# A change to a kernel

A Trainium2 kernel in raw Bass. Each change is traced through the code before it is run; then its result is given, and at the end why.

## The inputs

From the reference program:

~~~python
kernel_name = 'mk_prb_d1_jaxref_r4_610d8c'
~~~

The reference program's inputs, by name, type and shape:

~~~text
L0_attn_x: float32 [1, 2048, 512]
L0_attn_Wq: float32 [512, 512]
L0_attn_Wkv: float32 [512, 256]
L0_attn_Wo: float32 [512, 512]
L0_attn_bo: float32 [512]
L0_ffn_gate_W_packed: int32 [4096, 256]
L0_ffn_gate_scales: float32 [4096, 16]
L0_ffn_up_W_packed: int32 [4096, 256]
L0_ffn_up_scales: float32 [4096, 16]
L0_ffn_down_W_packed: int32 [512, 2048]
L0_ffn_down_scales: float32 [512, 128]
~~~

## The kernel

This version passes the check below. Parts that the changes do not touch are left out, as marked.

~~~python
import math
from collections import namedtuple
from contextlib import ExitStack
import numpy as np
import concourse.bass as bass
from concourse import mybir
F32 = mybir.dt.float32
F32R = mybir.dt.float32r
F16 = mybir.dt.float16
BF16 = mybir.dt.bfloat16
I32 = mybir.dt.int32
ALU = mybir.AluOpType
# ... lines 13 to 15 left out
P = 128
T, C = 2048, 512
HEADS, KVH, HD = 16, 4, 32
# ... lines 19 to 22 left out
KT = C // P
CH = 512
NCH = T // CH
TPC = CH // P
NT = T // P
# ... lines 28 to 33 left out
AUG = 8
# ... lines 35 to 45 left out
VPARTS = 4
TURN = 32
PSHIFT = 15 * math.log(2)
BLOCKS = [(TPC * c + i, m) for c in range(NCH) for i in range(TPC) for m in range(c + 1)]
NBLK = len(BLOCKS)
TILE_END = [sum(t <= tile for t, _ in BLOCKS) for tile in range(NT)]
# ... lines 52 to 54 left out
NPART = len(PARTS)
PART_OF = {n: PARTS.index((t, m // 2)) for n, (t, m) in enumerate(BLOCKS)}
# ... lines 57 to 64 left out
def row_block(t, j, low):
    a, count = j // (2 * TPC), part_columns(PARTS.index((t, j // (2 * TPC)))) // P
    return 2 * ROOM[t] + 4 * TPC * a + j % (2 * TPC) + (count if low else 0)
# ... lines 68 to 78 stand in the diff
    def put(table, at, what):
        at -= LEAD
        table[at if at >= 0 else at + SLOTS].append((int(at < 0), what))
# ... lines 82 to 85 left out
    for p, (t, a) in enumerate(PARTS):
        at = TILE_START[t] + t // TPC + PART_LAG[t // TPC][a]
        put(tables.part_at, at, p)
        put(tables.turn_at, at + TURN_LAG, p)
        if p in LAST_PART:
            put(tables.values_at, at + VALUES_LAG, t // 2)
            if t // 2 % 2:
                put(tables.copy_at, at + VALUES_LAG + 1, t // TPC)
    return tables
PLAN = plan()
DECODE_FROM = (8, 18, 28)
DECODE_AT = {s + step: (m, step) for m, s in enumerate(DECODE_FROM) for step in range(5)}
ROWS_HI_AT = {s + 5: m for m, s in enumerate(DECODE_FROM)}
# ... lines 99 to 106 stand in the diff
ROW_SUMS_AT, LAST_SUMS_AT = 3, 45
ADD_PARTS_AT, NORMALISE_AT, BIAS_AT = (5, 7, 9), 32, 11
OUTPUT_HI_AT, OUTPUT_LO_AT = 38, 39
# ... lines 110 to 126 left out
def build(nc, x, Wq, Wkv, Wo, bo, packed, scales, augq, augk, out):
    x_d = x.rearrange("b t c -> (b t) c")
    out_d = out.rearrange("b t c -> (b t) c")
    q_s = nc.dram_tensor("q_parts", [2, HEADS * HD, T], F32, kind="Internal").ap()
    k_s = nc.dram_tensor("k_parts", [2, KVH * HD, T], F32, kind="Internal").ap()
    v_s = nc.dram_tensor("v_parts", [KVH, P, NT, 4 * HD], F16, kind="Internal").ap()
    aug_s = nc.dram_tensor("aug_rows", [HEADS * AUG, T], F32, kind="Internal").ap()
    r_s = nc.dram_tensor("l_recips", [2, T], F32, kind="Internal").ap()
    o_s = nc.dram_tensor("o_heads", [2, HEADS, HD, T], F16, kind="Internal").ap()
    os_s = nc.dram_tensor("column_scales", [2, C], F32, kind="Internal").ap()
    w_s = nc.dram_tensor("wo_tops", [P], F32, kind="Internal").ap()
    with ExitStack() as ctx:
        def sb(name, shape, dt, c=ctx):
            return c.enter_context(nc.sbuf_tensor(name, shape, dt))
        def sem(name):
            return ctx.enter_context(nc.semaphore(name))
# ... lines 143 to 150 stand in the diff
        lacc = [sb(f"lacc{b}", [P, NT, NCH], F32) for b in range(2)]
        lsum = sb("lsum", [P, NT], F32)
        lrec = sb("lrec", [P, TURN], F32)
        lturn = sb("lturn", [P, TURN], F32)
        oscale = sb("oscale", [P, KT], F32)
        vscale = sb("vscale", [P, 1], F32)
        oback = sb("oback", [P, 1], F32)
# ... lines 158 to 164 left out
        rb_in = sem("rb_in")
        osum_done = sem("osum_done")
        on_done = sem("on_done")
        ohi_done = sem("ohi_done")
        olo_done = sem("olo_done")
        os_done = sem("os_done")
        os_out = sem("os_out")
        with ExitStack() as work:
            def tile(name, shape, dt):
                return sb(name, shape, dt, work)
            raw = [tile(f"raw{m}", [P, WORDS], I32) for m in range(3)]
            dec = tile("dec", [P, 2, WORDS], I32)
            wf = tile("wf", [P, 2 * WORDS], F32)
# ... lines 178 to 191 stand in the diff
            cur_done = sem("cur_done")
            wf_done = sem("wf_done")
            rowhi_done = sem("rowhi_done")
            rowlo_done = sem("rowlo_done")
            w_in = [sem(f"w_turned{m}") for m in range(3)]
            preamble(nc, locals())
# ... lines 198 to 205 stand in the diff
                       "exp_done", "r_out", "rb_in"))
    def row_sums(dve, h):
        dve.wait_ge(exp_done, after((h + 1) * NBLK))
# ... lines 209 to 219 left out
    def store_recips(sp, h):
        sp.wait_ge(rturn_done, h + 1)
        for b in range(P // TURN):
            sp.dma_start(r_s[h % 2].rearrange("(t b i) -> b t i", b=P // TURN, i=TURN)[b],
# ... lines 224 to 233 stand in the diff
            pool.wait_ge(o_out, 16 * VPARTS * NCH * (h + 1))
        else:
            pool.wait_ge(osum_done, (VPARTS - 1) * h + step)
# ... lines 237 to 245 stand in the diff
    def output_lo(pool, h):
        pool.wait_ge(ohi_done, h + 1)
        nc.gpsimd.tensor_tensor(onl[h % 2], o3[h % 2][:, 0, :], onh[h % 2], ALU.subtract).then_inc(olo_done, 1)
    return onh, onl, row_sums, store_recips, spread_recips, add_parts, normalise, output_hi, output_lo
def weight_steps(nc, e):
    packed, sc = e["packed"], e["sc"]
# ... lines 252 to 254 left out
    hi_rows = [t[:].bitcast(F16) for t in raw]
    HALVES = (1, 1, 2)
    def load_raw(sp, m, g):
        if m < 2:
            src = packed[m].rearrange("(g a p) w -> g p a w", a=2, p=P)[bass.ds(g, 1)]
# ... lines 260 to 262 left out
        for a in range(2):
            src = packed[2].rearrange("(k p) (g a w) -> g a p k w", p=P, a=2, w=GROUP // 4)[bass.ds(g, 1), a]
            sp.dma_start(raw[m][:].rearrange("p (a k w) -> p a k w", a=2, k=KT)[:, a],
                         src.rearrange("o p k w -> (o p) k w")).then_inc(raw_in[m], 16)
    def decode_step(dve, m, step, g, before):
# ... lines 268 to 280 left out
        if step >= 3:
# ... lines 282 to 286 left out
            codes = dec[:, b].bitcast(F16).rearrange("p (s j two) -> p s j two", j=BLOCK // 2, two=2)[:, :, :, 0]
            nc.vector.tensor_tensor(
                wf[:].rearrange("p (s j two) -> p s j two", j=BLOCK // 2, two=2)[:, :, :, b], codes,
                sc[m][:, bass.ds(g, 1), :].rearrange("p o s -> p (o s)").unsqueeze(2).broadcast_to([P, SB, BLOCK // 2]),
# ... lines 291 to 297 left out
    def turn_rows(sp, m, before, b, lo_row):
        for done, rows, dst in ((rowhi_done, hi_rows[m], wh[b]), (rowlo_done, lo_row, wl[b])):
            sp.wait_ge(done, before * 3 + m + 1)
            sp.dma_start_transpose(dst[:, m].rearrange("p a (k n) -> p (a k) n", n=P), rows).then_inc(w_in[m], 16)
    return load_raw, decode_step, rows_hi, rows_lo, turn_rows
def storing_steps(e):
    v_s, os_s, wh, acc, v_out, os_out = (e[n] for n in ("v_s", "os_s", "wh", "acc", "v_out", "os_out"))
    q_s, k_s, aug_s, qst, kst, p_out, q_in, k_in, k_last = (
        e[n] for n in ("q_s", "k_s", "aug_s", "qst", "kst", "p_out", "q_in", "k_in", "k_last"))
    vt = wh[1][:, 0:2].rearrange("p m a n -> p (m a n)").rearrange("p (j g a d) -> p j g a d", j=TPC, g=KVH, a=4)
    orows = acc[:, NT - 1, OROWS_AT:OROWS_AT + P]
# ... lines 309 to 312 left out
    def store_scales(sp):
        sp.dma_start(os_s.rearrange("r (k p) -> (r k) p", p=P), orows[0:2 * KT]).then_inc(os_out, 16)
    def first_head(sp, c):
        cols = slice(c * CH, (c + 1) * CH)
        sp.wait_ge(p_out[0], 32 * (c + 1))
# ... lines 318 to 323 stand in the diff
            sp.dma_start(qst[at:at + HD, c, :].bitcast(F32), q_s[part, 0:HD, cols]).then_inc(q_in[c], 16)
    return vt, orows, store_values, store_scales, first_head
# ... lines 326 to 333 stand in the diff
    k_in, q_in, p_out, v_out, cur_done = (e[n] for n in ("k_in", "q_in", "p_out", "v_out", "cur_done"))
    with ExitStack() as ctx:
        def sb(name, shape, dt):
# ... lines 337 to 342 stand in the diff
        augs = acc[:, 2 * TPC:2 * TPC + KT, :].rearrange("p k n -> p (k n)")
        augk_in = [t.rearrange("p (c n) -> p c n", n=CH) for t in (dec[:].rearrange("p a w -> p (a w)").bitcast(F32), wf[:])]
        wkv = xl[:, :, (NCH - 1) * CH:].bitcast(F32)
        xt = [[sb(f"xt{part}{i}", [P, KT, CH], F32R) for i in range(2)] for part in range(2)]
        wq = [sb(f"wq{part}", [P, KT, C], F32R) for part in range(2)]
        wkvs = [sb(f"wkvs{part}", [P, KT, 2 * KVH * HD], F32R)[:] for part in range(2)]
        ph = [o3[0][:, i, :].bitcast(F32R) for i in range(2)]
        pl = [o3[0][:, 2, :].bitcast(F32R), wl[1][:, 0].rearrange("p a n -> p (a n)").bitcast(F32R)]
        vsum = wh[1][:, 2].rearrange("p a n -> p (a n)").bitcast(F32)
        vt, orows, store_values, _, first_head = storing_steps(e)
        small, used = acc[:, NT - 1, :], [0]
        def table(*dims):
            size = int(np.prod(dims))
            at = small[:, used[0]:used[0] + size]
            used[0] += size
            return at.rearrange("p (a b) -> p a b", a=dims[0]) if len(dims) == 2 else at
# ... lines 359 to 388 left out
        pool_step = sem("pool_step")
# ... lines 390 to 431 left out
        with nc.Block() as block:
            @block.sync
            def _(sp):
# ... lines 435 to 444 left out
                for h in range(2):
                    rows = slice(h * TPC // 2, (h + 1) * TPC // 2)
# ... lines 447 to 463 left out
                for c in range(NCH):
                    cols = slice(c * CH, (c + 1) * CH)
                    if c + 2 < NCH:
                        load_x(c + 2)
                    for j in range(NPROJ):
                        n = NPROJ * c + j
                        dst = k_s if j == 0 else q_s
                        rows = slice(0, P) if j == 0 else slice((j - 1) * P, j * P)
                        sp.wait_ge(part_lo, n + 1)
                        sp.dma_start(dst[0, rows, cols], ph[n % 2].bitcast(F32)).then_inc(p_out[j], 16)
                        sp.dma_start(dst[1, rows, cols], pl[n % 2].bitcast(F32)).then_inc(p_out[j], 16)
# ... lines 475 to 478 left out
                        if (c, j) == (1, 0):
                            sp.wait_ge(augq_done, NCH)
                            sp.dma_start(aug_s, augs).then_inc(aug_out, 16)
# ... lines 482 to 489 left out
            def _(pool):
                def normalise(c):
                    pool.wait_ge(rs_done, c + 1)
                    for j in range(POOL_TILES, TPC):
                        last = nc.gpsimd.tensor_scalar(xin[c % 2][:, j, :], xin[c % 2][:, j, :], mv[:, j, 0:1],
# ... lines 495 to 505 stand in the diff
                nc.gpsimd.memset(qst[0:HD, :, :].bitcast(F32), 0.0).then_inc(cleared, 1)
                pool.wait_ge(kv_hi, 1)
# ... lines 508 to 514 left out
                nc.gpsimd.memset(kst[0:HD, :].bitcast(F32), 0.0).then_inc(cleared, 1)
                pool.wait_ge(augk_loaded, 32)
                pool.wait_ge(cleared, CLEARED)
                for c in range(NCH):
                    nc.gpsimd.tensor_scalar(kst[0:AUG, c * CH:(c + 1) * CH], augk_in[c // 2][0:AUG, c % 2], 1.0,
# ... lines 520 to 531 left out
            def _(pe):
# ... lines 533 to 575 left out
                for c in range(NCH):
# ... lines 577 to 589 left out
                    if c == NCH - 1:
                        pe.wait_ge(os_done, 1)
                        pe.wait_ge(xl_done, KT * NCH)
                        nc.tensor.transpose(turn[0][0:2 * KT, 0:P], oboth, ident[:]).then_inc(os_turned, 1)
                        turn_v(c)
            @block.scalar
            def _(act):
# ... lines 597 to 607 left out
                def values_hi(c):
# ... lines 609 to 613 left out
                    nc.scalar.activation(vt[:, :, :, 0, :], vps[:].rearrange("p (j g d) -> p j g d", j=TPC, g=KVH),
                                         ACT.Copy, scale=vscale[:, 0:1]).then_inc(v_hi, 1)
# ... lines 616 to 624 left out
                for k in range(KT):
                    act.wait_ge(xtlo_done, k + 1)
                    nc.scalar.activation(xh[:, k, 0:CH], first_ps[k][:], ACT.Copy, scale=XS).then_inc(xh_done, 1)
# ... lines 628 to 653 left out
            def _(dve):
# ... lines 655 to 721 left out
                def scale_tables():
                    rows = big[0].rearrange("p (g a) -> p g a", a=2)
# ... lines 724 to 734 left out
                    nc.vector.tensor_scalar(oboth[:, KT:].bitcast(I32), oscale[:].bitcast(I32), -1.0, float(254 << 23),
                                            ALU.mult, ALU.add).then_inc(os_done, 1)
                    nc.vector.tensor_copy(cur[0][:], tab[:, 0, :]).then_inc(cur_done, 1)
# ... lines 738 to 758 left out
                def value_scale():
# ... lines 760 to 765 left out
                    nc.vector.tensor_scalar(oback[:], vall, 1 / VS, None, ALU.mult).then_inc(vscale_done, 1)
# ... lines 767 to 805 left out
                values_lo(NCH - 1)
def main_loop(nc, e):
    q_s, k_s, v_s, aug_s, o_s, os_s, w_s, lacc = (
# ... lines 809 to 816 stand in the diff
        e[n] for n in ("Wo", "o_out", "on_out", "osum_done", "on_done", "ohi_done", "olo_done", "os_out", "lsum_done",
                       "exp_done"))
    k_in, k_last, v_in, q_in, p_out, v_out, cur_done, wf_done, rowlo_done, w_in = (
        e[n] for n in ("k_in", "k_last", "v_in", "q_in", "p_out", "v_out", "cur_done", "wf_done", "rowlo_done", "w_in"))
    with ExitStack() as ctx:
        def sb(name, shape, dt):
            return ctx.enter_context(nc.sbuf_tensor(name, shape, dt))
        def bank(name):
            return ctx.enter_context(nc.psum_tensor(name, [P, CH], F32))
        def sem(name):
            return ctx.enter_context(nc.semaphore(name))
        gl = [sb(f"gl{a}", [P, CH], F32) for a in range(2)]
# ... lines 829 to 844 stand in the diff
        s_ring = (s0_ps, s1_ps, s2_ps, s3_ps)
        y_ps = (s0_ps, s1_ps, o_ps, s2_ps, down_ps, gate_ps, up_ps, s3_ps)
        LAST = HEADS - 1
        column_inv, bias, bias_row = (o3[1][:, k, :] for k in range(3))
        lo_rows = [o[:, 1, :].bitcast(F16) for o in o3]
# ... lines 850 to 852 left out
        freed = [t[:].rearrange("p k t -> p (k t)") for t in (xh, xl)]
        quarters = [xh[:, :, k * CH:(k + 1) * CH] for k in range(NCH)]
# ... lines 855 to 857 left out
        pairs = ([t[0][:, 2] for t in (wh, wl)], [t[:].bitcast(F16).rearrange("p (g n) -> p g n", g=2) for t in raw[0:2]])
# ... lines 859 to 862 left out
        wmost, wleast, wtop, wbest, wscale, yback = (
            sc[0][:, k, 0:width] for k, width in enumerate((KVH, KVH, 1, 1, 1, 1)))
        wall = sc[1][:, 0:P // SB, :].rearrange("p a b -> p (a b)")
# ... lines 866 to 877 left out
        set_up = sem("set_up")
        block_done = sem("block_done")
# ... lines 880 to 882 left out
        turned = [sem(f"pair_turned{i}") for i in range(PH)]
# ... lines 884 to 903 left out
        base_done = sem("base_done")
        y_done = sem("y_done")
        y_read = sem("y_read")
# ... lines 907 to 913 stand in the diff
        def load_full(eng, c):
            cols = slice(c * CH, (c + 1) * CH)
            for part in range(2):
                for g0, g1 in ((0, 2), (2, FULL)) if c == 1 else ((0, FULL),):
                    dst = pairs[part][g0 // 2] if c == 1 else whole[c][part]
                    eng.dma_start(dst[:, 0:g1 - g0, :], o_s[part, g0 * REP:g1 * REP, :, cols]
                                  .rearrange("(g r) d t -> (r d) g t", r=REP)).then_inc(o_in[c], 16)
        def load_rest(eng, c):
            cols = slice(c * CH, (c + 1) * CH)
            for part in range(2):
                eng.dma_start(out_part(part, c, FULL)[0:(REP - 1) * HD], o_s[part, FULL * REP:LAST, :, cols]
                              .rearrange("r d t -> (r d) t")).then_inc(o_in[c], 16)
        def load_last(eng, part, src):
            for c in range(NCH):
                eng.dma_start(out_part(part, c, KVH - 1)[(REP - 1) * HD:], src[c * HD:(c + 1) * HD, :]
                              ).then_inc(last_in[c], 16)
        def load_x(eng, c):
            tiles = TPC // len(xr[c])
            for k, part in enumerate(xr[c]):
                at = c * CH + k * tiles * P
                eng.dma_start(part, x_d[at:at + tiles * P, :].rearrange("(j p) h -> p j h", p=P)).then_inc(x_back[c], 16)
        def loop(eng, body):
            body(-1, 1, range(SLOTS - LEAD, SLOTS))
            for i in range(HEADS):
                body(i, i % 2, range(SLOTS + 2))
        def items(table, i, s):
            return [(i + ahead, what) for ahead, what in table[s] if 0 <= i + ahead < HEADS]
        SEEDED = (gelu_done, prod_done, exp_done, oraw_done, plo_done, il_done, down_done, square_done)
        def since(base, k, ring):
            return base + max(k - ring + 1, 0)
        GU = 2 * NCH
        ND = NCH * TPC
        with nc.Block() as block:
            @block.sync
            def _(sp):
                def load_k(i):
                    sp.wait_ge(block_done, i * NBLK)
                    for part, at in ((0, HD), (0, 2 * HD), (1, 3 * HD)):
                        sp.dma_start(kst[at:at + HD, :].bitcast(F32), k_s[part, bass.ds(i // REP * HD, HD), :]
                                     ).then_inc(k_in, 16)
                def load_v(i):
                    sp.wait_ge(values_done, i * UNITS)
                    for part in range(2):
                        sp.dma_start(vst[:, :, part * HD:(part + 1) * HD],
# ... lines 958 to 967 stand in the diff
                store_values(sp, NCH - 1)
                store_scales(sp)
# ... lines 970 to 974 left out
                def turn(h, p):
# ... lines 976 to 981 left out
                    at = row_block(t, 2 * TPC * a, False)
                    sp.dma_start_transpose(pt[:, at:at + 2 * count, :], pair[n % PH][:, 0:2 * count * P]
                                           ).then_inc(turned[n % PH], 16)
                def body(i, par, slots):
                    for s in slots:
# ... lines 987 to 990 left out
                        if s == LOAD_V_AT and i and i % REP == 0:
# ... lines 992 to 998 left out
                                gather_o(h, c)
                        if i and s == STORE_RECIPS_AT:
# ... lines 1001 to 1009 stand in the diff
                                m = TURN_ROWS_AT[s]
                                sp.wait_ge((gate_done, up_done, down_done)[m], after(i * ND) if m == 2 else i * GU)
                                turn_rows(sp, m, i + 1, 1 - par, lo_rows[1 - par])
                            if s in LOAD_RAW_AT and i + 2 < HEADS:
# ... lines 1014 to 1016 left out
                        if i == LAST:
                            if s == LOAD_EARLY_AT:
                                load_early()
                            if s == LOAD_FULL_AT:
                                sp.wait_ge(gate_done, LAST * GU + GU // 2)
                                sp.wait_ge(up_done, LAST * GU + GU // 2)
                                sp.wait_ge(on_out, 32 * (HEADS - REP))
# ... lines 1024 to 1031 left out
                def first_raw():
# ... lines 1033 to 1035 left out
                    sp.wait_ge(os_out, 16)
                    for row, src in ((column_inv, os_s[1]), (bias, bo)):
                        sp.dma_start(row, src.rearrange("(o n) -> o n", o=1).broadcast_to([P, C])).then_inc(bias_in, 16)
                def gather_o(h, c):
# ... lines 1040 to 1044 left out
                    for part in range(VPARTS):
                        sp.dma_start(o3[h % 2][c * HD:(c + 1) * HD, part, :],
                                     oraw[part * HD:(part + 1) * HD, :]).then_inc(o_out, 16)
# ... lines 1048 to 1051 left out
                def load_early():
                    sp.wait_ge(wf_done, 6 * HEADS)
                    sp.wait_ge(rowlo_done, 3 * HEADS)
                    for turned in w_in:
                        sp.wait_ge(turned, 16 * W_DMAS * HEADS)
                    for g in range(KVH):
                        sp.dma_start(wo[g], Wo.rearrange("(r g d) n -> g r d n", r=REP, g=KVH)[g]).then_inc(wo_in, 16)
                    sp.dma_start(column, os_s[0].rearrange("(o n) -> o n", o=1).broadcast_to([P, C])).then_inc(column_in, 16)
                def spread_tops():
# ... lines 1061 to 1063 left out
                    sp.dma_start(wall, w_s.rearrange("(o n) -> o n", o=1).broadcast_to([P, P])).then_inc(wall_in, 16)
# ... lines 1065 to 1070 left out
                sp.wait_ge(olo_done, HEADS)
                load_last(sp, 1, onl[LAST % 2])
                for n in range(NT):
                    sp.wait_ge(y_read, n + 1)
                    sp.dma_start(out_d[n * P:(n + 1) * P, :], acc[:, n, :]).then_inc(out_done, 16)
# ... lines 1076 to 1078 left out
            def _(pe):
# ... lines 1080 to 1096 left out
                def body(i, par, slots):
                    def mlp(s, half):
# ... lines 1099 to 1106 left out
                        for q in range(6 * part + 3 * half, 6 * part + 3 * half + 3):
# ... lines 1108 to 1113 left out
                            rhs = (xh, xh, xl)[term][:, k, w * CH:(w + 1) * CH]
# ... lines 1115 to 1117 left out
                    def block(h, n):
                        t, m = BLOCKS[n]
                        c, i4, g = t // TPC, t % TPC, h * NBLK + n
                        if n == 0:
                            pe.wait_ge(k_in, K_FIRST + h // REP * 48)
# ... lines 1123 to 1133 stand in the diff
                        if u == 0:
                            pe.wait_ge(v_in, (h // REP + 1) * 32)
                        for n in range(max(last - PH + 1, 0), last + 1):
                            pe.wait_ge(turned[n % PH], 16 * (n // PH + 1))
                        if u % 2 == 0:
                            pe.wait_ge(oraw_done, after(h * NCH + u // 2))
                        todo = []
                        for j in range(2 * u + 2):
                            for low, of in ((False, 0), (False, 1), (True, 0)):
                                at = row_block(2 * u + 1, j, low)
                                first = row_block(2 * u, j, low) if j <= 2 * u else at
# ... lines 1145 to 1151 stand in the diff
                            mm = nc.tensor.matmul(dst if tok else dst.rearrange("p (a n) -> p a n", a=2), lhs, rhs,
                                                  start=k < VPARTS, stop=k + VPARTS >= len(todo), skip_group_check=True)
                        mm.then_inc(values_done, 1)
# ... lines 1155 to 1165 left out
                def project(n, groups):
                    c, t = n // TPC, n % TPC
                    for g in groups:
                        for q, (part, rhs) in enumerate(((0, woh), (0, wol), (1, woh))):
                            mm = nc.tensor.matmul(y_ps[n % len(y_ps)][:], out_part(part, c, g)[:, t * P:(t + 1) * P],
# ... lines 1171 to 1177 stand in the diff
                pe.wait_ge(wo_lo, KVH)
                pe.wait_ge(o_in[0], 16 * FULL_DMAS[0])
                pe.wait_ge(exp_done, after(HEADS * NBLK))
                project(0, first)
                project(1, first)
                pe.wait_ge(gelu_done, after(HEADS * GU))
                pe.wait_ge(prod_done, after(HEADS * GU))
                for t in range(TPC):
                    for half in range(2):
                        down(HEADS * NCH - 1, t, half, (down_ps, gate_ps, up_ps, s3_ps)[t])
                pe.wait_ge(oraw_done, after(HEADS * NCH))
# ... lines 1189 to 1191 left out
                for t in range(TPC):
                    pe.wait_ge(acc_done, after((HEADS * NCH - 1) * TPC + t + 1))
# ... lines 1194 to 1202 left out
            def _(act):
                def body(i, par, slots):
# ... lines 1205 to 1215 left out
                    def exp(h, n):
                        t, m = BLOCKS[n]
                        p, cols = h * NPART + PART_OF[n], columns(t, m)
                        act.wait_ge(shift_done, h * NT + t + 1)
                        if p >= PR:
                            act.wait_ge(plo_done, after(p + 1 - PR))
                        if n == 0 and h >= 2:
                            act.wait_ge(lsum_done, h - 1)
                        at = m % 2 * CH
# ... lines 1225 to 1227 left out
                    def part_hi(h, p):
                        n, cols = h * NPART + p, part_columns(p)
                        act.wait_ge(exp_done, after(h * NBLK + max(k for k in PART_OF if PART_OF[k] == p) + 1))
                        if n >= PH:
                            act.wait_ge(turned[n % PH], 16 * (n // PH))
                        nc.scalar.activation(pair[n % PH][:, 0:cols], p32[n % PR][:, 0:cols], ACT.Copy).then_inc(phi_done, 1)
                    def o_copy(h, c):
                        act.wait_ge(values_done, h * UNITS + 2 * c + 2)
                        if h * NCH + c:
                            act.wait_ge(o_out, (h * NCH + c) * 16 * VPARTS)
# ... lines 1238 to 1257 left out
                def wo_high(g):
                    if g == 0:
                        act.wait_ge(wscale_done, 1)
# ... lines 1261 to 1267 stand in the diff
                    load_rest(act, c)
                act.wait_ge(il_done, after(HEADS * GU))
                load_x(act, 1)
                act.wait_ge(up_done, HEADS * GU)
# ... lines 1272 to 1274 left out
                act.wait_ge(ohi_done, HEADS)
                load_last(act, 0, onh[LAST % 2])
                act.wait_ge(values_done, HEADS * UNITS)
# ... lines 1278 to 1282 left out
            def _(dve):
                def accumulate(n, bank):
                    dve.wait_ge(down_done, after(n + 1))
                    dve.wait_ge(acc_done, after(n))
                    before = acc[:, n % NT, :] if n >= NT else bias_row
                    nc.vector.tensor_tensor(acc[:, n % NT, :], bank[:], before, ALU.add).then_inc(acc_done, 1)
                def body(i, par, slots):
                    nxt = (i + 1) % HEADS
# ... lines 1291 to 1313 left out
                    def best(h, n):
                        t, m = BLOCKS[n]
                        c, tile, cols = t // TPC, h * NT + t, columns(t, m)
                        bank = s_ring[n % len(s_ring)]
                        dve.wait_ge(block_done, h * NBLK + n + 1)
                        if m == 0 and tile >= 2:
                            dve.wait_ge(shift_done, tile - 1)
                        if m < c:
                            nc.vector.tensor_reduce(mxp[t % 2][:, m:m + 1], bank[:, 0:cols], AX.X, ALU.max).then_inc(red_done, 1)
# ... lines 1323 to 1326 left out
                    def negate(h, n):
# ... lines 1328 to 1331 left out
                        dve.wait_ge(red_done, h * NBLK + n + 1)
# ... lines 1333 to 1337 left out
                        if tile >= len(shift):
                            before = tile - len(shift)
                            dve.wait_ge(exp_done, after(before // NT * NBLK + TILE_END[before % NT]))
# ... lines 1341 to 1386 left out
                def wo_max(g):
                    dve.wait_ge(wo_in, 16 * KVH)
                    if g == 0:
                        dve.wait_ge(wf_done, 6 * HEADS)
# ... lines 1391 to 1397 left out
                def wo_scale():
# ... lines 1399 to 1408 left out
                    nc.vector.tensor_scalar(yback, wbest, oback[:, 0:1], 1 / OS, ALU.mult, ALU.mult).then_inc(wstep, 1)
# ... lines 1410 to 1416 left out
                def scale_sums(c):
                    part = acc[:, c * TPC:(c + 1) * TPC, :]
                    dve.wait_ge(acc_done, after((HEADS - 1) * NT + (c + 1) * TPC))
                    if c == 0:
                        dve.wait_ge(column_in, 16)
                    nc.vector.tensor_tensor(part, part, column.unsqueeze(1).broadcast_to([P, TPC, C]), ALU.mult
                                            ).then_inc(scaled, 1)
                def add_x(c):
                    dve.wait_ge(scaled, c + 1)
                    dve.wait_ge(x_back[c], 16 * len(xr[c]))
                    tiles = TPC // len(xr[c])
                    for k, x in enumerate(xr[c]):
# ... lines 1429 to 1441 stand in the diff
                for t in range(TPC):
                    accumulate((HEADS * NCH - 1) * TPC + t, (down_ps, gate_ps, up_ps, s3_ps)[t])
# ... lines 1444 to 1446 left out
                for n in range(NT):
# ... lines 1448 to 1451 left out
                    nc.vector.scalar_tensor_tensor(acc[:, n, :], y_ps[n % len(y_ps)][:], yback, acc[:, n, :],
                                                   ALU.mult, ALU.add).then_inc(y_read, 1)
            @block.gpsimd
            def _(pool):
                def body(i, par, slots):
                    def part_lo(h, p):
                        n, cols = h * NPART + p, part_columns(p)
                        pool.wait_ge(phi_done, n + 1)
                        nc.gpsimd.tensor_tensor(pair[n % PH][:, cols:2 * cols], p32[n % PR][:, 0:cols],
                                                pair[n % PH][:, 0:cols], ALU.subtract).then_inc(plo_done, 1)
# ... lines 1462 to 1468 left out
                    for s in slots:
# ... lines 1470 to 1486 left out
                        if s in ROWS_LO_AT and i < LAST:
                            m = ROWS_LO_AT[s]
                            if i:
                                pool.wait_ge(osum_done, (VPARTS - 1) * i)
# ... lines 1491 to 1503 left out
def _alibi_rows():
    start = 2.0 ** (-2.0 ** (-(np.log2(HEADS) - 3.0)))
    pos = np.arange(T, dtype=np.float64)
    rows = np.zeros((HEADS, AUG, T))
# ... lines 1508 to 1513 left out
        rows[i, 2], rows[i, 3] = hi, lo
        rows[i, 4] = _round12(a)
        rows[i, 5] = a - rows[i, 4]
        rows[i, 6] = _round12(c)
        rows[i, 7] = c - rows[i, 6]
# ... lines 1519 to 1540 left out
~~~

## The check

Each version is built for the chip and then run in the instruction-level simulator with its race detector on. The run must end, and the outputs must be finite and agree with the reference within bounds. A version can fail by a data race, a semaphore race, a deadlock, NaN or inf, wrong values, a read of memory that it has not written, or a refusal by the build. The simulator fills memory that was never written with NaN and refuses most reads of bytes that still belong to an earlier tile.

## Change 1, to the kernel above

~~~diff
--- before.py
+++ after.py
@@ -68,11 +68,11 @@
 def units_in_room(t):
     near = [ROOM[t] < ROOM[o % NT] + o % NT + 1 and ROOM[o % NT] < ROOM[t] + t + 1 for o in range(t - NT, t // 2 * 2)]
     return [o // 2 for o, hit in zip(range(t - NT, t // 2 * 2), near) if hit]
-LEAD = 6
+LEAD = 8
 TILE_START = tuple(range(4)) + (4, 6, 8, 10) + (12, 16, 19, 23) + (26, 31, 36, 41)
 EXP_LAG = ((1,), (1, 1), (1, 1, 2), (1, 1, 2, 3))
 PART_LAG = ((2,), (2,), (2, 3), (2, 3))
-TURN_LAG, VALUES_LAG = 2, 6
+TURN_LAG, VALUES_LAG = 2, 8
 Plan = namedtuple("Plan", "block_at exp_at part_at turn_at values_at copy_at")
 def plan():
     tables = Plan(*([[] for _ in range(SLOTS + 2)] for _ in Plan._fields))
@@ -99,8 +99,8 @@
 ROWS_LO_AT = {s + 6: m for m, s in enumerate(DECODE_FROM)}
 TURN_ROWS_AT = {s + 8: m for m, s in enumerate(DECODE_FROM)}
 LOAD_RAW_AT = {s + 11: m for m, s in enumerate(DECODE_FROM)}
-LOAD_Q_AT = {2: 0, 9: 1, 21: 2, 40: 3}
-LOAD_K_AT, LOAD_V_AT = 39, 0
+LOAD_Q_AT = {0: (0, 2), 6: (0, 3), 20: (1, 0), 37: (1, 1)}
+LOAD_K_AT, LOAD_V_AT = 37, 0
 GATHER_AT = {1: 3, 7: 0, 15: 1, 30: 2}
 STORE_RECIPS_AT, SPREAD_RECIPS_AT, STORE_ON_AT = 5, 11, 42
 LOAD_EARLY_AT, LOAD_FULL_AT, SPREAD_TOPS_AT, LOAD_X_AT = 12, 25, 27, 41
@@ -143,8 +143,7 @@
         xh = sb("xh", [P, KT, T], F16)
         xl = sb("xl", [P, KT, T], F16)
         acc = sb("acc", [P, NT, C], F32)
-        ident = sb("ident", [P, P], F32)
-        mask_ts = sb("mask_ts", [P, P], BF16)
+        mask_row = sb("mask_row", [P, CH], BF16)
         sc = [sb(f"sc{m}", [P, NG, SB], F32) for m in range(3)]
         tab = sb("tab", [P, NG, 6], F32)
         o3 = [sb(f"o3_{b}", [P, VPARTS, CH], F32) for b in range(2)]
@@ -178,14 +177,14 @@
             wh = [tile(f"wh{b}", [P, 3, 2, C], F16) for b in range(2)]
             wl = [tile(f"wl{b}", [P, 3, 2, C], F16) for b in range(2)]
             cur = [tile(f"cur{b}", [P, 6], F32) for b in range(2)]
-            qst = tile("qst", [P, NCH, CH], F32R)
+            qst = tile("qst", [P, 2, CH], F32R)
             kst = tile("kst", [P, T], F32R)
             vst = tile("vst", [P, NT, 2 * HD], F16)
             raw_in = [sem(f"raw_in{m}") for m in range(3)]
             k_in = sem("k_in")
             k_last = sem("k_last")
             v_in = sem("v_in")
-            q_in = [sem(f"q_in{c}") for c in range(NCH)]
+            q_in = [sem(f"q_in{c}") for c in range(2)]
             p_out = [sem(f"p_out{j}") for j in range(1 + KVH)]
             v_out = sem("v_out")
             dec_step = sem("dec_step")
@@ -198,8 +197,9 @@
             main_loop(nc, locals())
 def after(signals):
     return signals + 1
-def output_steps(nc, e, rb):
+def output_steps(nc, e):
     o3, lacc, lsum, lrec, lturn, r_s = (e[n] for n in ("o3", "lacc", "lsum", "lrec", "lturn", "r_s"))
+    rb = [o[:, 2:4, CH // 2:] for o in o3]
     onh, onl = ([o[:, part, 0:CH // 2].bitcast(F16) for o in o3] for part in (2, 3))
     o_out, on_out, recip_done, rturn_done, lsum_done, osum_done, on_done, ohi_done, olo_done, exp_done, r_out, rb_in = (
         e[n] for n in ("o_out", "on_out", "recip_done", "rturn_done", "lsum_done", "osum_done", "on_done", "ohi_done", "olo_done",
@@ -224,10 +224,11 @@
                          lturn[b * TURN:b * TURN + NT, :]).then_inc(r_out, 16)
     def spread_recips(sp, h):
         sp.wait_ge(r_out, 16 * (P // TURN) * (h + 1))
-        if h:
-            sp.wait_ge(on_done, h)
-        sp.dma_start(rb[:], r_s[h % 2].rearrange("(c o t) -> c o t", o=1, t=CH).broadcast_to([NCH, HD, CH])
-                     ).then_inc(rb_in, 16)
+        sp.wait_ge(osum_done, (VPARTS - 1) * (h + 1))
+        for c in range(NCH):
+            sp.dma_start(rb[h % 2][c * HD:(c + 1) * HD],
+                         r_s[h % 2, c * CH:(c + 1) * CH].rearrange("(o a t) -> o a t", o=1, a=2).broadcast_to([HD, 2, CH // 2])
+                         ).then_inc(rb_in, 16)
     def add_parts(pool, h, step):
         o = o3[h % 2]
         if step == 0:
@@ -237,9 +238,9 @@
         nc.gpsimd.tensor_tensor(o[:, 0, :], o[:, 0, :], o[:, step + 1, :], ALU.add).then_inc(osum_done, 1)
     def normalise(pool, h):
         on = o3[h % 2][:, 0, :]
-        pool.wait_ge(rb_in, 16 * (h + 1))
+        pool.wait_ge(rb_in, 16 * NCH * (h + 1))
         pool.wait_ge(osum_done, (VPARTS - 1) * (h + 1))
-        nc.gpsimd.tensor_tensor(on, on, rb[:], ALU.mult).then_inc(on_done, 1)
+        nc.gpsimd.tensor_tensor(on.rearrange("p (a t) -> p a t", a=2), on.rearrange("p (a t) -> p a t", a=2), rb[h % 2], ALU.mult).then_inc(on_done, 1)
     def output_hi(act, h):
         act.wait_ge(on_done, h + 1)
         nc.scalar.activation(onh[h % 2], o3[h % 2][:, 0, :], ACT.Copy).then_inc(ohi_done, 1)
@@ -318,6 +319,8 @@
         for part, at in ((0, HD), (0, 2 * HD), (1, 3 * HD)):
             sp.dma_start(kst[at:at + HD, cols].bitcast(F32), k_s[part, 0:HD, cols]
                          ).then_inc(k_in if c < NCH - 1 else k_last, 16)
+        if c >= 2:
+            return
         sp.wait_ge(p_out[1], 32 * (c + 1))
         sp.dma_start(qst[0:AUG, c, :].bitcast(F32), aug_s[0:AUG, cols]).then_inc(q_in[c], 16)
         for part, at in ((0, HD), (1, 2 * HD), (0, 3 * HD)):
@@ -326,8 +329,8 @@
 def preamble(nc, e):
     (x_d, Wq, Wkv, scales, augq, augk, q_s, k_s, v_s, aug_s) = (
         e[n] for n in ("x_d", "Wq", "Wkv", "scales", "augq", "augk", "q_s", "k_s", "v_s", "aug_s"))
-    xh, xl, acc, ident, mask_ts, sc, tab, oscale, vscale, oback, os_s, os_done, os_out = (
-        e[n] for n in ("xh", "xl", "acc", "ident", "mask_ts", "sc", "tab", "oscale", "vscale",
+    xh, xl, acc, mask_row, sc, tab, oscale, vscale, oback, os_s, os_done, os_out = (
+        e[n] for n in ("xh", "xl", "acc", "mask_row", "sc", "tab", "oscale", "vscale",
                        "oback", "os_s", "os_done", "os_out"))
     dec, wf, wh, wl, cur, qst, kst, o3 = (
         e[n] for n in ("dec", "wf", "wh", "wl", "cur", "qst", "kst", "o3"))
@@ -337,6 +340,7 @@
             return ctx.enter_context(nc.sbuf_tensor(name, shape, dt))
         def sem(name):
             return ctx.enter_context(nc.semaphore(name))
+        ident = sb("ident", [P, P], F32)
         xin = [acc[:, i * TPC:(i + 1) * TPC, :] for i in range(2)]
         wqn = acc[:, 2 * TPC:2 * TPC + KT, :]
         sraw = [acc[:, 2 * TPC + KT + m, :] for m in range(3)]
@@ -495,11 +499,11 @@
                                                        rs[:, j:j + 1], ALU.subtract, ALU.mult)
                     last.then_inc(xn_rest, 1)
                 nc.gpsimd.memset(ident[:], 0.0).then_inc(pool_step, 1)
-                nc.gpsimd.memset(mask_ts[:], 0.0).then_inc(pool_step, 1)
+                nc.gpsimd.memset(mask_row[:], 0.0).then_inc(pool_step, 1)
                 pool.wait_ge(pool_step, 2)
                 nc.gpsimd.affine_select(out=ident[:], in_=ident[:], compare_op=ALU.not_equal, fill=1.0, base=0,
                                         pattern=[[-1, P]], channel_multiplier=1).then_inc(ident_done, 1)
-                nc.gpsimd.affine_select(out=mask_ts[:], in_=mask_ts[:], compare_op=ALU.is_ge, fill=-1e30, base=0,
+                nc.gpsimd.affine_select(out=mask_row[:, CH - P:], in_=mask_row[:, CH - P:], compare_op=ALU.is_ge, fill=-1e30, base=0,
                                         pattern=[[-1, P]], channel_multiplier=1).then_inc(pool_step, 1)
                 nc.gpsimd.memset(vt[:, :, :, 1, :], 1.0).then_inc(vt_filled, 1)
                 nc.gpsimd.memset(vt[:, :, :, 3, :], 0.0).then_inc(vt_filled, 1)
@@ -809,8 +813,8 @@
         e[n] for n in ("q_s", "k_s", "v_s", "aug_s", "o_s", "os_s", "w_s", "lacc"))
     lrec = e["lrec"]
     x_d, out_d, bo, raw, dec, wf, sc = (e[n] for n in ("x_d", "out_d", "bo", "raw", "dec", "wf", "sc"))
-    xh, xl, acc, mask_ts, tab, oback = (
-        e[n] for n in ("xh", "xl", "acc", "mask_ts", "tab", "oback"))
+    xh, xl, acc, mask_row, tab, oback = (
+        e[n] for n in ("xh", "xl", "acc", "mask_row", "tab", "oback"))
     wh, wl, cur, qst, kst, vst, o3 = (
         e[n] for n in ("wh", "wl", "cur", "qst", "kst", "vst", "o3"))
     Wo, o_out, on_out, osum_done, on_done, ohi_done, olo_done, os_out, lsum_done, exp_done = (
@@ -829,16 +833,13 @@
         prod = [sb(f"prod{a}", [P, CH], F32) for a in range(2)]
         ih = [sb(f"ih{b}", [P, 2, CH], F16) for b in range(2)]
         il = [sb(f"il{b}", [P, 2, CH], F16) for b in range(2)]
-        rb = sb("rb", [P, CH], F32)
-        PR, PH = 2, 3
+        PR, PH = 3, 4
         p32 = [sb(f"p32_{i}", [P, 2 * CH], F32) for i in range(PR)]
         pair = [sb(f"pair{i}", [P, 4 * CH], F16) for i in range(PH)]
         pt = sb("pt", [P, 2 * RING, P], F16)
-        zeros = sb("zeros", [P, HD], F16)
         mxp = [sb(f"mxp{i}", [P, NCH], F32) for i in range(2)]
         mxt = [sb(f"mxt{i}", [P, 1], F32) for i in range(2)]
         shift = [sb(f"shift{i}", [P, 1], F32) for i in range(4)]
-        mask_row = sb("mask_row", [P, CH], BF16)
         oraw = sb("oraw", [P, CH], F32)
         gate_ps, up_ps, down_ps, o_ps, s0_ps, s1_ps, s2_ps, s3_ps = (
             bank(n) for n in ("gate_ps", "up_ps", "down_ps", "o_ps", "s0_ps", "s1_ps", "s2_ps", "s3_ps"))
@@ -907,7 +908,7 @@
         out_done = sem("out_done")
         load_raw, decode_step, rows_hi, rows_lo, turn_rows = weight_steps(nc, e)
         (onh, onl, row_sums, store_recips, spread_recips, add_parts, normalise, output_hi, output_lo
-         ) = output_steps(nc, e, rb)
+         ) = output_steps(nc, e)
         _, _, store_values, store_scales, first_head = storing_steps(e)
         FULL = KVH - 1
         FULL_DMAS = (2, 4, 2, 2)
@@ -958,10 +959,11 @@
                                      v_s[i // REP, :, :, 2 * part * HD:(2 * part + 1) * HD]).then_inc(v_in, 16)
                 def load_q(i, c):
                     cols = slice(c * CH, (c + 1) * CH)
-                    sp.wait_ge(block_done, (i - 1) * NBLK + TILE_END[c * TPC + TPC - 1])
-                    sp.dma_start(qst[0:AUG, c, :].bitcast(F32), aug_s[bass.ds(i * AUG, AUG), cols]).then_inc(q_in[c], 16)
+                    h, b = i - (c < 2), c % 2
+                    sp.wait_ge(block_done, h * NBLK + TILE_END[(c + 2) % NCH * TPC + TPC - 1])
+                    sp.dma_start(qst[0:AUG, b, :].bitcast(F32), aug_s[bass.ds(i * AUG, AUG), cols]).then_inc(q_in[b], 16)
                     for part, at in ((0, HD), (1, 2 * HD), (0, 3 * HD)):
-                        sp.dma_start(qst[at:at + HD, c, :].bitcast(F32), q_s[part, bass.ds(i * HD, HD), cols]).then_inc(q_in[c], 16)
+                        sp.dma_start(qst[at:at + HD, b, :].bitcast(F32), q_s[part, bass.ds(i * HD, HD), cols]).then_inc(q_in[b], 16)
                 for seeded in SEEDED:
                     sp.sem_inc(seeded, 1)
                 turn_rows(sp, 2, 0, 0, acc[:, 2 * TPC + KT + 2, :].bitcast(F16))
@@ -1001,9 +1003,10 @@
                             store_recips(sp, i - 1)
                         if i and s == SPREAD_RECIPS_AT:
                             spread_recips(sp, i - 1)
+                        for ahead, c in [LOAD_Q_AT[s]] if s in LOAD_Q_AT else ():
+                            if i + ahead < HEADS:
+                                load_q(i + ahead, c)
                         if i < LAST:
-                            if s in LOAD_Q_AT:
-                                load_q(i + 1, LOAD_Q_AT[s])
                             if s == LOAD_K_AT and (i + 1) % REP == 0:
                                 load_k(i + 1)
                             if s in TURN_ROWS_AT:
@@ -1123,11 +1126,11 @@
                         if h == 0 and m == NCH - 1:
                             pe.wait_ge(k_last, 48)
                         if i4 == 0 and m == 0:
-                            pe.wait_ge(q_in[c], (h + 1) * 64)
+                            pe.wait_ge(q_in[c % 2], (2 * h + c // 2 + 1) * 64)
                         if g >= len(s_ring):
                             pe.wait_ge(exp_done, after(g + 1 - len(s_ring)))
                         cols = columns(t, m)
-                        nc.tensor.matmul(s_ring[n % len(s_ring)][:, 0:cols], qst[:, c, i4 * P:(i4 + 1) * P],
+                        nc.tensor.matmul(s_ring[n % len(s_ring)][:, 0:cols], qst[:, c % 2, i4 * P:(i4 + 1) * P],
                                          kst[:, m * CH:m * CH + cols], start=True, stop=True).then_inc(block_done, 1)
                     def values(h, u):
                         last = h * NPART + LAST_PART[u]
@@ -1145,7 +1148,7 @@
                                 rows = pt[:, first:at + 1:at - first, :] if first < at else pt[:, at, :]
                                 todo.append((vst[:, j, of * HD:(of + 1) * HD], rows, 0 if first < at else P))
                                 if u == 0 and len(todo) == VPARTS - 1:
-                                    todo.append((zeros[:], rows, 0))
+                                    todo.append((mask_row[:, 0:HD].bitcast(F16), rows, 0))
                         for k, (lhs, rhs, tok) in enumerate(todo):
                             g = k % VPARTS
                             dst = o_ps[g * HD:(g + 1) * HD, u % 2 * 2 * P + tok:(u % 2 + 1) * 2 * P]
@@ -1171,7 +1174,7 @@
                                                   rhs[:, g, :], start=(g == 0 and q == 0), stop=(g == KVH - 1 and q == 2))
                     if KVH - 1 in groups:
                         mm.then_inc(y_done, 1)
-                pe.wait_ge(set_up, 6)
+                pe.wait_ge(set_up, 3)
                 pe.wait_ge(square_done, after(0))
                 loop(pe, body)
                 first, last = range(KVH - 1), range(KVH - 1, KVH)
@@ -1261,7 +1264,7 @@
                         act.wait_ge(gate_done, LAST * GU)
                         act.wait_ge(up_done, LAST * GU)
                     nc.scalar.activation(woh[:, g, :], wo[g], ACT.Copy, scale=wscale).then_inc(wo_hi, 1)
-                act.wait_ge(set_up, 6)
+                act.wait_ge(set_up, 3)
                 loop(act, body)
                 act.wait_ge(on_out, 32 * LAST)
                 for c in range(2):
@@ -1429,13 +1432,10 @@
                         part = acc[:, c * TPC + k * tiles:c * TPC + (k + 1) * tiles, :]
                         last = nc.vector.tensor_tensor(part, part, x, ALU.add)
                     last.then_inc(base_done, 1)
-                nc.vector.memset(zeros[:], 0.0).then_inc(set_up, 1)
                 for b in range(2):
                     nc.vector.memset(lacc[b][:], 0.0).then_inc(set_up, 1)
-                nc.vector.memset(mask_row[:, 0:CH - P], 0.0).then_inc(set_up, 1)
-                nc.vector.tensor_copy(mask_row[:, CH - P:], mask_ts[:]).then_inc(set_up, 1)
                 nc.vector.memset(lrec[:], 0.0).then_inc(set_up, 1)
-                dve.wait_ge(set_up, 6)
+                dve.wait_ge(set_up, 3)
                 loop(dve, body)
                 scale_sums(0)
                 add_x(0)
~~~

### Trace

1. The diff, in order.
- LEAD 6→8 and VALUES_LAG 6→8: plan tables.
- LOAD_Q_AT holds (ahead, chunk); LOAD_K_AT 39→37.
- `ident` moves into the preamble; `mask_ts` goes; `mask_row` becomes outer.
- `qst` has two chunks and `q_in` two semaphores.
- `rb` becomes `o3[b][:, 2:4, 256:]`; `spread_recips` issues four DMAs, with a new wait; `normalise` has a new count and 3-D patterns.
- `first_head` skips q for c≥2.
- The mask is built directly in `mask_row`.
- `load_q`, `block`: chunk c%2.
- PR 2→3, PH 3→4: `p32`, `pair`, `turned`.
- `zeros` is replaced by `mask_row[:, 0:HD]`; set_up 6→3.

2. Plan. Tile 15's last part has at = 41+3+3 = 47. Values go to 47+8-8 = 47, as 47+6-6 before; the copy goes to 48. The tables have SLOTS+2 lists, so SLOTS is at least 47. Copy of c=0: 3+0+2+9-8 = 6, before its gather at 7. Values and copies keep their slots, while blocks, exps, parts and turns move two slots earlier. With SLOTS 47 the prologue is slots 39 to 46, and at=0..7 of the next head wraps there. A larger SLOTS only moves it later. The new K slot 37 follows the last block (44-8 = 36) and precedes slot 39. The order holds.

3. Are the two q buffers overwritten early? Head i, chunk 2, buffer 0: `h = i - (c < 2)` = i, and the wait is `TILE_END[(c + 2) % NCH * TPC + TPC - 1]` = TILE_END[3], all of chunk 0. Chunk 3 waits TILE_END[7]. For (1,0), h is the running head and the index is 11, chunk 2; for (1,1) it is 15. Each load waits for the last reader of its buffer.

4. Counts on q_in. Each load has four DMAs of 16, so 64. `(2 * h + c // 2 + 1) * 64` gives 64 at h=0,c=0, then 128 at c=2, 192 at h=1,c=0. A later load starts only after blocks which themselves waited for the earlier 64, so partial increments of two loads cannot mix. At the last head, `i + ahead < HEADS` admits (0,2),(0,3) and drops (1,0),(1,1). In the prologue i=-1, slot 37 is outside 39..46, so no duplicate load occurs.

5. Can these loads deadlock? Chunk 0 occupies at=0..3, before slot 0's load; chunk 1 ends at 10+1-8 = 3, before the load at 6; chunk 2 starts at 4. Chunk 3 starts at 18 and chunk 2 ends at 17, before the load at 20. Chunk 3 ends at 36, before 37; next chunk 1 starts at SLOTS-4. Every load precedes its user by slots and follows its blocker.

6. Head 0's chunks 2 and 3 are now read by `load_q` without the `p_out[1]` wait, since `if c >= 2: return` stands before it. Is q_s landed? The last j=1 store is n = 16 (five projections per chunk), and `ph[n % 2]` is rewritten at n=18, whose writer has to see that store complete. The writer's wait, and any p_out wait in the loop, lie in lines left out. Printed lines show no unordered read beyond that, and main_loop does still take `p_out`. Old head 1 drew from the same 128 rows under the same chain. This remains a modest risk.

7. Does `rb` collide with its hosts? onh and onl take `o[:, part, 0:CH // 2]` of parts 2 and 3, columns 0..255; rb takes 256..511 of those parts. lo_rows takes part 1, on part 0. The remaining readers of the right halves are two of the three adds, and `sp.wait_ge(osum_done, (VPARTS - 1) * (h + 1))` covers them; gathers into the parts were awaited by the adds through o_out. bias_row in o3[1] part 2 belongs to head 0's accumulation and was already overwritten by head 1's gather, before rb arrives. The halves are disjoint and the adds are ordered.

8. The removed `on_done` wait also protected r_s[h % 2] from store_recips two heads on. Is that lost? Pool runs normalise(h) at slot 32, after rb_in 64*(h+1), and add_parts(h+1) only at slots 5, 7, 9 of the next iteration. spread(h+1) waits for those adds, so store_recips(h+2) follows on SP after the reads of h. The same chain keeps rb_in increments of h and h+1 apart.

9. SP at slot 11 now waits for Pool's slot 9. The gather of c=3 is at slot 1 and stores at 5, both earlier on SP. Pool's part_lo work to slot 9 needs `part_hi`, which waits for its exps and for the turn four parts back; parts are at least a slot apart there, with a turn lag of two, so those turns stand before slot 11. No cycle in the body. The tail for the last head (lines 1065-1070) is left out: a spread placed before the last gather would hang, but nothing printed shows that order.

10. Shapes. `r_s[h % 2, c*CH:(c+1)*CH]` as [1,2,256] broadcasts to [32,2,256], matching rb's 32 partitions by 2 by 256. The normalise operands are [128,2,256], SBUF only, legal on GpSimd.
The reuse of o3 by gather of head h+2 rests on hidden waits; normalise precedes ohi, olo and the output store, so any wait on that store covers rb too.

11. Mask. `mask_row` is memset whole, then `pool.wait_ge(pool_step, 2)`, then columns 384..511 are selected in place; Trainium skill's GPSIMD page requires a wait between such Pool instructions only for partitions of other cores, and one is present anyway. Columns 0..31 stay zero: bf16 zero bits are f16 zero, a legal [128,32] stationary operand. DVE's former copy, which read mask_ts from the same block, had the same ordering need. set_up is now incremented by two lacc memsets and lrec: exactly 3.

12. Rings. `exp` waits `after(p + 1 - PR)`: p=3 waits for part 0's plo. `part_hi` n=4 waits turned[0]≥16. The values loop covers the last four turns, each residue once, and earlier ones by implication. Turned increments for n+4 wait behind turn n. Values two slots later may make a turn wait longer for its room, but it waits only for older units, whose turns are earlier on SP.

13. Space per partition in the main phase: +4096 (p32) +4096 (pair) -4096 (qst) -2048 (rb) -64 (zeros) -256 (mask_ts) -512 (ident) = +1216 bytes; mask_row only moves. The total cannot be formed from printed lines.
Any hidden alias of qst's former four chunks cannot be judged.

14. Forecast. The riskiest new access is the reciprocal DMA into o3; the osum_done wait and disjoint halves close it. The q ring closes by the block_done waits. No failure follows from printed lines; the hidden tail order and 1216 bytes remain, so a pass is likeliest.

Verdict before the run: it passes the check (chance of passing: 70 in 100).

### Result

The version passed the check. It also gave the right result on a Trainium2 chip.

## Why change 1 passed

A near version deadlocked:

~~~text
DeadlockException: Deadlock detected!
simulate(): machine quiescent with 23 timeline(s) still parked — deadlock:
  core 0 I-1226: parked on SemWait { wait: SyncWait { sync_type: semaphore, id: 203, ant_name: Some("plo_done"), wait_mode: sem_ge_imm, wait_value: Some(2), wait_reg: None }, receive_overhead_ns: 0 }
  core 0 I-15123: parked on SemWait { wait: SyncWait { sync_type: semaphore, id: 193, ant_name: Some("set_up"), wait_mode: sem_ge_imm, wait_value: Some(6), wait_reg: None }, receive_overhead_ns: 4 }
[cut]
~~~

From that version to this one:

~~~diff
--- before.py
+++ after.py
@@ -1175,5 +1175,5 @@
                     if KVH - 1 in groups:
                         mm.then_inc(y_done, 1)
-                pe.wait_ge(set_up, 6)
+                pe.wait_ge(set_up, 3)
                 pe.wait_ge(square_done, after(0))
                 loop(pe, body)
@@ -1265,5 +1265,5 @@
                         act.wait_ge(up_done, LAST * GU)
                     nc.scalar.activation(woh[:, g, :], wo[g], ACT.Copy, scale=wscale).then_inc(wo_hi, 1)
-                act.wait_ge(set_up, 6)
+                act.wait_ge(set_up, 3)
                 loop(act, body)
                 act.wait_ge(on_out, 32 * LAST)
~~~

The place where it could most easily have broken is the start gate `set_up`. Change 1 removes three of its increments on the Vector engine: the memset of `zeros`, the memset of `mask_row[:, 0:CH - P]` and the copy from `mask_ts`. Two lacc memsets and the `lrec` memset stay, each with `.then_inc(set_up, 1)`, so the semaphore ends at 3. Three engines wait on it, and here all three ask for 3: `pe.wait_ge(set_up, 3)`, `act.wait_ge(set_up, 3)`, `dve.wait_ge(set_up, 3)`.

The near version differs only in keeping 6 in the Tensor and Scalar waits. Its message shows I-15123 parked on `set_up` with `wait_value: Some(6)`, a value that nothing can supply. With Tensor and Scalar held before `loop`, no block and no exp is issued. The wait on `plo_done` for 2 fits this: one comes from the `SEEDED` increment, and the second needs `part_lo`, which waits for `phi_done` from the Scalar engine. Which engine I-15123 belongs to is not printed.

The rule comes from the code and the message: a wait may not ask for more than the remaining increments give. The run on the chip passed too.

The trace in hindsight. The deciding step is 11, whose "exactly 3" is the right recount; it did not name the three waits that had to follow.

Steps 6, 9, 10 and 13 rested on left-out lines: the `p_out` ordering, the tail order, the reuse of `o3`, and the space total. The pass settles these for this build and run.

To carry over. When a change removes instructions that increment a start semaphore, recount the increments left and compare every engine's wait on it, since one wait left at the old count stops that engine before its loop.
